# A change to a kernel

A Trainium2 kernel in Tile for eight cores. Each change is traced through the code before it is run; then its result is given, and at the end why.

## The inputs

From the reference program:

~~~python
kernel_name = 'mk_flamingo_gated_d1_seqx_r4_1cbab5'
~~~

The reference program's inputs, by name, type and shape, before any split over the cores:

~~~text
x: bfloat16 [2, 1024, 256]
ctx_1024: bfloat16 [2, 64, 256]
g_xattn: bfloat16 [1]
g_ffn: bfloat16 [1]
L0_xattn_Wq: bfloat16 [256, 1024]
L0_xattn_Wk: bfloat16 [256, 1024]
L0_xattn_Wv: bfloat16 [256, 1024]
L0_xattn_Wo: bfloat16 [1024, 256]
L0_xattn_bo: bfloat16 [256]
L0_ffn_gate_w: bfloat16 [256, 8]
L0_ffn_w1: bfloat16 [8, 256, 1024]
L0_ffn_b1: bfloat16 [8, 1024]
L0_ffn_w2: bfloat16 [8, 1024, 256]
L0_ffn_b2: bfloat16 [8, 256]
~~~

## The kernel

This version passes the check below.

~~~python
from contextlib import ExitStack
from concourse import mybir
import concourse.bass as bass
from concourse.libnrt import CoreAddress, get_dma_mask_from_physical, logical_to_physical_core_id
from concourse.masks import make_identity
BF = mybir.dt.bfloat16
F32 = mybir.dt.float32
U32 = mybir.dt.uint32
AF = mybir.ActivationFunctionType
ALU = mybir.AluOpType
AX = mybir.AxisListType
WF = 640
def input_shard_spec():
    return {"x": ("core_a", ("core_b", "hbm"), None), "ctx_1024": ("core_a", None, None)}
def nth_engine(mask, n):
    return [1 << i for i in range(16) if mask >> i & 1][n]
def kernel(tc, ins, outs):
    nc = tc.nc
    V, S, P, T = nc.vector, nc.scalar, nc.gpsimd, nc.tensor
    with (
        tc.sbuf_pool(name="sb", bufs=1) as sb,
        tc.psum_pool(name="ps", bufs=5) as ps,
        tc.psum_pool(name="po", bufs=1) as po,
        nc.allow_low_precision(reason="bf16 probabilities and residual"),
        tc.manual_schedule(),
        ExitStack() as stack,
    ):
        n_ps = [0]
        def bank(dt=F32):
            n_ps[0] += 1
            return ps.tile([128, 512 if dt == F32 else 1024], dt, tag="bank", name=f"bank{n_ps[0]}")
        def tile(shape, dt, name):
            return sb.tile(shape, dt, name=name)
        xt = tile([128, 2, 256], BF, "xt")
        ctx = tile([64, 256], BF, "ctx")
        wq = tile([128, 2, 1024], BF, "wq")
        wk = tile([128, 2, 1024], BF, "wk")
        wv = tile([128, 2, 1024], BF, "wv")
        wo = tile([128, 8, 256], BF, "wo")
        qsrc = ins["L0_xattn_Wq"].rearrange("(c p) f -> p c f", p=128)
        S.preload_act_table_set("natural_log_exp_and_others")
        nc.sync.dma_start(out=xt[:], in_=ins["x"].rearrange("o (t p) d -> p (o t) d", p=128))
        gx = tile([128, 2], BF, "gx")
        nc.sync.dma_start(out=wk[:], in_=ins["L0_xattn_Wk"].rearrange("(c p) f -> p c f", p=128))
        nc.sync.dma_start(out=ctx[:], in_=ins["ctx_1024"].rearrange("o k d -> (o k) d"))
        nc.sync.dma_start(out=wq[:, :, 0:512], in_=qsrc[:, :, 0:512])
        nc.sync.dma_start(out=wq[:, :, 512:1024], in_=qsrc[:, :, 512:1024])
        nc.sync.dma_start(out=gx[:, 0:1], in_=ins["g_xattn"][:].unsqueeze(0).broadcast_to([128, 1]))
        bo = tile([1, 256], BF, "bo")
        nc.sync.dma_start(out=bo[:], in_=ins["L0_xattn_bo"][:].unsqueeze(0))
        nc.sync.dma_start(out=wv[:], in_=ins["L0_xattn_Wv"].rearrange("(c p) f -> p c f", p=128))
        nc.sync.dma_start(out=wo[:], in_=ins["L0_xattn_Wo"].rearrange("(c p) f -> p c f", p=128))
        nc.sync.dma_start(out=gx[:, 1:2], in_=ins["g_ffn"][:].unsqueeze(0).broadcast_to([128, 1]))
        cw1 = tile([128, 2], F32, "cw1")
        gate = tile([128, 2, 8], BF, "gate")
        nc.sync.dma_start(out=gate[:], in_=ins["L0_ffn_gate_w"].rearrange("(c p) e -> p c e", p=128))
        b1r = tile([64, 128], BF, "b1r")
        nc.sync.dma_start(out=b1r[:], in_=ins["L0_ffn_b1"].rearrange("e (j p) -> (e j) p", p=128))
        w1p = tile([128, 8, 2, WF], BF, "w1p")
        for e in range(8):
            nc.sync.dma_start(
                out=w1p[:, e], in_=ins["L0_ffn_w1"][e].rearrange("(c p) f -> p c f", p=128)[:, :, 0:WF]
            )
        warm = tile([128, 512], BF, "warm")
        V.memset(warm[:], 0.0)
        ones = tile([128, 128], BF, "ones")
        V.memset(ones[:], 1.0)
        onesf = tile([128, 128], F32, "onesf")
        V.memset(onesf[:], 1.0)
        eps = tile([128, 1], F32, "eps")
        V.memset(eps[:], 1e-5)
        ind2 = tile([128, 2], BF, "ind2")
        V.memset(ind2[:], 0.0)
        V.memset(ind2[0:64, 0:1], 1.0)
        V.memset(ind2[64:128, 1:2], 1.0)
        onesq = tile([128, 128], BF, "onesq")
        V.memset(onesq[:], 1.0 / 256.0)
        mone = tile([128, 2], F32, "mone")
        V.memset(mone[:], -1.0)
        ident = tile([128, 128], BF, "ident")
        make_identity(nc, ident[:])
        pieces = [(0, slice(0, 256)), (1, slice(0, 160)), (1, slice(160, 256))]
        yall = [tile([128, 7, 256], BF, f"yall{t}") for t in range(2)]
        for piece in yall:
            P.memset(piece[:], 0.0)
        lall = tile([1, 4, 8], F32, "lall")
        cc = stack.enter_context(
            tc.collective(
                replica_groups=[list(range(8))], shared_outs=[lall[:, 0:3, :], *(piece[:] for piece in yall)], sems=1 + len(pieces)
            )
        )
        recv = cc.sems
        def dummies(n):
            w = bank()
            for _ in range(n):
                T.matmul(w[:], lhsT=warm[:, 0:128], rhs=warm[:], start=True, stop=True)
        dummies(5)
        st1 = tile([128, 2, 6], F32, "st1")
        mv1 = tile([128, 2, 2], F32, "mv1")
        ln1 = tile([128, 2], F32, "ln1")
        rs1 = tile([128, 2], F32, "rs1")
        xn = tile([128, 2, 256], BF, "xn")
        xnT = tile([128, 2, 256], BF, "xnT")
        for t in range(2):
            V.bn_stats(out=st1[:, t, :], in_=xt[:, t, :])
            V.bn_aggr(out=mv1[:, t, :], in_=st1[:, t, :])
            S.activation(out=ln1[:, t : t + 1], in_=mv1[:, t, 1:2], func=AF.Ln, bias=eps[:])
            S.activation(out=rs1[:, t : t + 1], in_=ln1[:, t : t + 1], func=AF.Exp, scale=-0.5)
        g2 = tile([128, 2], F32, "g2")
        tg = tile([128, 2], F32, "tg")
        tgbo = tile([128, 256], BF, "tgbo")
        P.memset(tgbo[:], 0.0)
        P.memset(cw1[:], 0.0)
        def tanh_gate(i):
            c = slice(i, i + 1)
            P.tensor_scalar(g2[:, c], gx[:, c], 2.0, 80.0, op0=ALU.mult, op1=ALU.min)
            S.activation(out=g2[:, c], in_=g2[:, c], func=AF.Exp)
            P.tensor_scalar(g2[:, c], g2[:, c], 1.0, None, op0=ALU.add)
            P.tensor_tensor(tg[:, c], g2[:, c], mone[:, c], op=ALU.pow)
            P.tensor_scalar(tg[:, c], tg[:, c], -2.0, 1.0, op0=ALU.mult, op1=ALU.add)
        ctxT = tile([128, 2, 64], BF, "ctxT")
        outp = [(0, slice(0, 256)), (1, slice(0, 128)), (1, slice(128, 256))]
        obank = [po.tile([128, 512], F32, tag=f"obank{n}", name=f"obank{n}") for n in range(3)]
        ob = [obank[n][:, 0 : cols.stop - cols.start] for n, (_, cols) in enumerate(outp)]
        def residual(ns=range(3)):
            for n in ns:
                t, cols = outp[n]
                T.matmul(ob[n], lhsT=ident[:], rhs=xt[:, t, cols], start=True, stop=False, skip_group_check=True)
        residual(range(2))
        dummies(2)
        for t in range(2):
            V.tensor_scalar(
                xn[:, t, :], xt[:, t, :], mv1[:, t, 0:1], rs1[:, t : t + 1], op0=ALU.subtract, op1=ALU.mult
            )
        tp = bank(BF)
        for c in range(2):
            T.transpose(tp[:, c * 64 : (c + 1) * 64], ctx[:, c * 128 : (c + 1) * 128], ident[0:64, 0:64])
        S.copy(ctxT[:].rearrange("p c k -> p (c k)"), tp[:, 0:128])
        for t in range(2):
            tp = bank(BF)
            for c in range(2):
                T.transpose(tp[:, c * 128 : (c + 1) * 128], xn[:, t, c * 128 : (c + 1) * 128], ident[:])
            V.tensor_copy(xnT[:, :, t * 128 : (t + 1) * 128], tp[:, 0:256].rearrange("p (c k) -> p c k", c=2))
        def ctx_proj(w):
            b = [bank(), bank()]
            for j in range(8):
                for c in range(2):
                    T.matmul(
                        b[j // 4][:, j % 4 * 64 : (j % 4 + 1) * 64],
                        lhsT=w[:, c, j * 128 : (j + 1) * 128],
                        rhs=ctxT[:, c, :],
                        start=(c == 0),
                        stop=(c == 1),
                    )
            return [x[:, 0:256] for x in b]
        def flat(ap):
            return ap.rearrange("p j k -> p (j k)")
        kT = tile([128, 8, 64], BF, "kT")
        vT = tile([128, 8, 64], BF, "vT")
        kb = ctx_proj(wk)
        S.mul(flat(kT[:, 0:4, :]), kb[0], 0.125)
        V.tensor_scalar(flat(kT[:, 4:8, :]), kb[1], 0.125, None, op0=ALU.mult)
        tanh_gate(0)
        P.tensor_scalar(tgbo[0:1, :], bo[:], tg[0:1, 0:1], None, op0=ALU.mult)
        qT = tile([128, 8, 256], BF, "qT")
        def q_proj(g, copy):
            b = bank()
            for jj in range(2):
                j = 2 * g + jj
                for c in range(2):
                    T.matmul(
                        b[:, jj * 256 : (jj + 1) * 256],
                        lhsT=wq[:, c, j * 128 : (j + 1) * 128],
                        rhs=xnT[:, c, :],
                        start=(c == 0),
                        stop=(c == 1),
                    )
            copy(qT[:, 2 * g : 2 * g + 2, :].rearrange("p j k -> p (j k)"), b[:])
        def tok(t):
            return slice(t * 128, (t + 1) * 128)
        def half(h):
            return slice(h * 64, (h + 1) * 64)
        nmx = tile([128, 2, 2, 2, 4], BF, "nmx")
        rcx = tile([128, 2, 2, 2, 2, 2], BF, "rcx")
        et = tile([128, 2, 2, 2, 256], BF, "et")
        pT = tile([128, 2, 2, 2, 256], BF, "pT")
        vwo = tile([128, 2, 2, 2, 256], BF, "vwo")
        sT = {}
        def row_max(u, b):
            for t in range(2):
                for jj in range(4):
                    for par in range(2):
                        T.matmul(
                            b[par][:, (t * 4 + jj) * 64 : (t * 4 + jj + 1) * 64],
                            lhsT=qT[half(par), 4 * u + jj, tok(t)],
                            rhs=kT[half(par), 4 * u + jj, :],
                            start=True,
                            stop=True,
                        )
            for par in range(2):
                V.tensor_reduce(
                    out=nmx[:, par, u].rearrange("p t j -> p (t j)"),
                    in_=b[par][:].rearrange("p (h k) -> p h k", h=8),
                    axis=AX.X,
                    op=ALU.max,
                    negate=True,
                )
        def scores_T(u, b):
            sT[u] = b
            for i in range(2):
                for s in range(2):
                    j = 4 * u + 2 * s + i
                    for par in range(2):
                        T.matmul(
                            b[s][half(par ^ s), i * 256 : (i + 1) * 256],
                            lhsT=kT[half(par), j, :],
                            rhs=qT[half(par), j, :],
                            start=(i == 0),
                            stop=True,
                            skip_group_check=True,
                        )
        wide = tile([128, 2, 2, 2, 2, 64], BF, "wide")
        def widen(columns):
            for s in range(2):
                for pos in range(2):
                    V.tensor_copy(
                        wide[:, s, :, :, pos, :], columns(s, pos).unsqueeze(3).broadcast_to([128, 2, 2, 64])
                    )
        def subtract_max(u):
            b = sT[u]
            widen(lambda s, pos: nmx[:, pos ^ s, u, :, 2 * s : 2 * s + 2].rearrange("p t i -> p i t"))
            for s in range(2):
                for i in range(2):
                    for t in range(2):
                        T.matmul(
                            b[s][:, i * 256 + t * 128 : i * 256 + t * 128 + 128],
                            lhsT=wide[:, s, i, t].rearrange("p h k -> p (h k)"),
                            rhs=ident[:],
                            start=False,
                            stop=True,
                            skip_group_check=True,
                        )
        def exps(u):
            b = sT[u]
            for s in range(2):
                S.activation(out=et[:, u, s].rearrange("p i k -> p (i k)"), in_=b[s][:], func=AF.Exp)
        def sums(u, b):
            for s in range(2):
                for t in range(2):
                    for i in range(2):
                        n = (s * 2 + t) * 2 + i
                        T.matmul(
                            b[:, 2 * n : 2 * n + 2], lhsT=et[:, u, s, i, tok(t)], rhs=ind2[:], start=True, stop=True
                        )
            return b
        def reciprocals(u, b):
            V.reciprocal(rcx[:, u].rearrange("p s t i h -> p (s t i h)"), b[:, 0:16])
        def spread(u, b):
            for s in range(2):
                for i in range(2):
                    for t in range(2):
                        n = (s * 2 + i) * 2 + t
                        for h in range(2):
                            for pos in range(2):
                                T.transpose(
                                    b[h][half(pos), n * 64 : (n + 1) * 64],
                                    rcx[half(h), u, s, t, i, pos : pos + 1].broadcast_to([64, 64]),
                                    ident[half(h), half(h)],
                                )
        def all_probs(u, b):
            widen(lambda s, pos: rcx[:, u, s, :, :, pos].rearrange("p t i -> p i t"))
            for s in range(2):
                for i in range(2):
                    for t in range(2):
                        n = (s * 2 + i) * 2 + t
                        T.transpose(
                            b[:, n * 128 : (n + 1) * 128], wide[:, s, i, t].rearrange("p h k -> p (h k)"), ident[:]
                        )
            V.tensor_tensor(
                pT[:, u].rearrange("p s i k -> p (s i k)"), et[:, u].rearrange("p s i k -> p (s i k)"), b[:], op=ALU.mult
            )
        def probs(u, h, b):
            def of(x):
                return x[:, u].rearrange("p s i (t h k) -> p (s i t) h k", t=2, h=2)[:, :, h, :]
            V.tensor_tensor(of(pT), of(et), b[h][:, 0:512].rearrange("p (n k) -> p n k", k=64), op=ALU.mult)
        def vwo_half(u, copies):
            b = [bank(), bank()]
            for i in range(2):
                for s in range(2):
                    j = 4 * u + 2 * s + i
                    for par in range(2):
                        T.matmul(
                            b[s][half(par ^ s), i * 256 : (i + 1) * 256],
                            lhsT=vT[half(par), j, :],
                            rhs=wo[half(par), j, :],
                            start=True,
                            stop=True,
                        )
            for s in range(2):
                if copies[s] is not None:
                    copies[s](vwo[:, u, s].rearrange("p i k -> p (i k)"), b[s][:])
        tc.mark_branch_hint_location("redo", 0)
        q_proj(0, V.tensor_copy)
        q_proj(1, S.copy)
        q_proj(2, S.copy)
        q_proj(3, V.tensor_copy)
        scores_T(0, [bank(), bank()])
        exps(0)
        vb = ctx_proj(wv)
        for i in range(2):
            V.tensor_scalar(flat(vT[:, 4 * i : 4 * i + 4, :]), vb[i], tg[:, 0:1], None, op0=ALU.mult)
        scores_T(1, [bank(), bank()])
        exps(1)
        def out_bias(ns=range(3)):
            for n in ns:
                t, cols = outp[n]
                T.matmul(ob[n], lhsT=ones[:], rhs=tgbo[:, cols], start=False, stop=False, skip_group_check=True)
        def attn_out(n, u):
            t, cols = outp[n]
            for s in range(2):
                for i in range(2):
                    T.matmul(
                        ob[n],
                        lhsT=pT[:, u, s, i, tok(t)],
                        rhs=vwo[:, u, s, i, cols],
                        start=False,
                        stop=(u == 1 and s == 1 and i == 1),
                        skip_group_check=True,
                    )
        reciprocals(0, sums(0, obank[2][:, 0:16]))
        out_bias(range(2))
        vwo_half(0, (S.copy, S.copy))
        sp0 = [bank(BF), bank(BF)]
        spread(0, sp0)
        s1 = sums(1, obank[2][:, 32:48])
        probs(0, 0, sp0)
        reciprocals(1, s1)
        probs(0, 1, sp0)
        clamped = tile([128, 32], BF, "clamped")
        unsafe = tile([128, 32], BF, "unsafe")
        every = rcx[:].rearrange("p u s t i h -> p (u s t i h)")
        V.tensor_scalar(clamped[:], every, 1e-30, 1e30, op0=ALU.max, op1=ALU.min)
        V.tensor_tensor(unsafe[:], clamped[:], every, op=ALU.not_equal)
        vwo_half(1, (S.copy, S.copy))
        sp1 = [bank(BF), bank(BF)]
        spread(1, sp1)
        count = bank()
        attn_out(0, 0)
        flag = tile([1, 1], U32, "flag")
        some = tile([1, 1], F32, "some")
        T.matmul(count[:, 0:32], lhsT=onesq[:], rhs=unsafe[:], start=True, stop=True)
        probs(1, 0, sp1)
        probs(1, 1, sp1)
        V.tensor_reduce(out=some[:], in_=count[0:1, 0:32], axis=AX.X, op=ALU.max)
        V.tensor_scalar(flag[:], some[:], 0.0, None, op0=ALU.is_gt)
        tanh_gate(1)
        attn_out(1, 0)
        residual(range(2, 3))
        out_bias(range(2, 3))
        attn_out(2, 0)
        for c in range(2):
            T.matmul(count[:, 32:40], lhsT=onesq[:], rhs=gate[:, c, :], start=(c == 0), stop=(c == 1))
        gatec = tile([128, 2, 8], BF, "gatec")
        V.tensor_tensor(gatec[:], gate[:], count[:, 32:40].unsqueeze(1).broadcast_to([128, 2, 8]), op=ALU.subtract)
        attn_out(0, 1)
        spare = [bank() for _ in range(4)] + [bank(BF)]
        redo = nc.values_load(
            flag[:],
            min_val=0,
            max_val=1,
            skip_runtime_bounds_check_because="a comparison gives 0 or 1",
        )
        with tc.If(redo != 0, label="redo"):
            for u in range(2):
                row_max(u, spare[0:2])
                scores_T(u, spare[2:4])
                subtract_max(u)
                exps(u)
                reciprocals(u, sums(u, spare[0]))
                all_probs(u, spare[4])
            residual()
            out_bias()
            for n in range(3):
                attn_out(n, 0)
            attn_out(0, 1)
        attn_out(1, 1)
        attn_out(2, 1)
        x2 = tile([128, 2, 256], BF, "x2")
        st2 = tile([128, 3, 6], F32, "st2")
        mv2 = tile([128, 2, 2], F32, "mv2")
        ln2 = tile([128, 2], F32, "ln2")
        rs2 = tile([128, 2], F32, "rs2")
        fill = []
        def fillers(a, b, n=512):
            w = bank()
            fill[:] = [w]
            for e in range(a, b):
                T.matmul(w[:, 0:n], lhsT=w1p[:, e, 0, 0:128], rhs=warm[:, 0:n], start=True, stop=True)
        x2n = tile([128, 2, 256], BF, "x2n")
        x2nT = tile([128, 2, 256], BF, "x2nT")
        def transposed(src, t, dst, copy):
            tp = bank(BF)
            for c in range(2):
                T.transpose(tp[:, c * 128 : (c + 1) * 128], src[:, t, c * 128 : (c + 1) * 128], ident[:])
            copy(dst[:, :, tok(t)], tp[:, 0:256].rearrange("p (c k) -> p c k", c=2))
        def ln2_apply(t):
            V.tensor_scalar(
                x2n[:, t, :], x2[:, t, :], mv2[:, t, 0:1], rs2[:, t : t + 1], op0=ALU.subtract, op1=ALU.mult
            )
        x2T = tile([128, 2, 256], BF, "x2T")
        z = tile([128, 2, 8], F32, "z")
        zb = bank()
        def logits(t):
            for c in range(2):
                T.matmul(
                    zb[:, t * 8 : t * 8 + 8], lhsT=x2T[:, c, tok(t)], rhs=gatec[:, c, :], start=(c == 0), stop=(c == 1)
                )
        S.copy(x2[:, 0, :], ob[0])
        V.bn_stats(out=st2[:, 0, :], in_=ob[0])
        S.copy(x2[:, 1, 0:128], ob[1])
        S.copy(x2[:, 1, 128:256], ob[2])
        V.bn_stats(out=st2[:, 1, :], in_=ob[1])
        V.bn_aggr(out=mv2[:, 0, :], in_=st2[:, 0, :])
        V.bn_stats(out=st2[:, 2, :], in_=ob[2])
        transposed(x2, 0, x2T, S.copy)
        V.bn_aggr(out=mv2[:, 1, :], in_=st2[:, 1:3, :])
        transposed(x2, 1, x2T, V.tensor_copy)
        S.activation(out=ln2[:], in_=mv2[:, :, 1], func=AF.Ln, bias=eps[:])
        S.activation(out=rs2[:], in_=ln2[:], func=AF.Exp, scale=-0.5)
        logits(0)
        fillers(0, 1)
        logits(1)
        fillers(1, 2)
        V.tensor_scalar(z[:].rearrange("p t e -> p (t e)"), zb[:, 0:16], 1.0 / 1024.0, None, op0=ALU.mult)
        S.preload_act_table(AF.Gelu)
        lg = bank()
        for t in range(2):
            T.matmul(lg[0:1, 0:8], lhsT=rs2[:, t : t + 1], rhs=z[:, t, :], start=(t == 0), stop=(t == 1))
        fillers(2, 4)
        V.tensor_copy(lall[:, 3, :], lg[0:1, 0:8])
        b2b = tile([128, 8, 256], BF, "b2b")
        V.memset(b2b[0:1, 0, 0:1], 0.0)
        nc.sync.dma_start(out=b2b[:], in_=ins["L0_ffn_b2"][:].unsqueeze(0).broadcast_to([128, 8, 256]))
        ln2_apply(0)
        tp1 = bank(BF)
        T.transpose(tp1[:, 0:64], b1r[:], ident[0:64, 0:64])
        b1T = tile([128, 64], F32, "b1T")
        S.copy(b1T[:], tp1[:, 0:64])
        for arm in tc.SwitchCoreId([mybir.EngineType.Pool], n=128):
            rank = arm.logical % 8
            sends = []
            for slot in range(3):
                peer = rank // 4 * 4 + (rank - 1 - slot) % 4
                phys = logical_to_physical_core_id(arm.logical - rank + peer, arm.node_id_4)
                mask = get_dma_mask_from_physical(arm.pa.phys, phys)
                sends.append(
                    bass.RemoteDMATransfer(
                        dma_engine_mask=nth_engine(mask, slot),
                        srcs=[lall[:, 3, :]],
                        dsts=[
                            bass.Dst(
                                lall[:, slot, :],
                                rid=arm.pa.rid,
                                pnc=CoreAddress.from_physical(phys).pnc,
                                write_sem=recv[0].sem,
                            )
                        ],
                        alu_op=bass.HOSTGEN_ALU_COPY,
                    )
                )
            cc.remote_dma_fused(sends)
        cc.wait_inc(recv[0], 3, acquire=[lall[:, 0:3, :]])
        ln2_apply(1)
        transposed(x2n, 0, x2nT, S.copy)
        transposed(x2n, 1, x2nT, S.copy)
        fillers(4, 7)
        fillers(7, 8, 64)
        logit = tile([1, 8], F32, "logit")
        V.tensor_reduce(out=logit[:], in_=lall[:].rearrange("p r e -> p e r"), axis=AX.X, op=ALU.add)
        top = tile([1, 8], F32, "top")
        V.max(top[:], logit[:])
        idx = tile([1, 8], U32, "idx")
        V.max_index(idx[:], top[:], logit[:])
        def load_idx(eng):
            return nc.values_load_multi_w_load_instructions(
                idx[0:1, 0:2],
                engines=(eng.engine,),
                min_val=0,
                max_val=7,
                skip_runtime_bounds_check_because="max_index over 8 values returns 0..7",
            )[1]
        w1r = tile([128, 2, 2, 1024 - WF], BF, "w1r")
        w2s = tile([128, 2, 8, 256], BF, "w2s")
        es = load_idx(nc.sync)
        def load_w2(k, c):
            nc.sync.dma_start(
                out=w2s[:, k, c],
                in_=ins["L0_ffn_w2"][bass.ds(es[k], 1)].rearrange("o (c p) f -> p (o c) f", p=128)[:, c],
            )
        def load_w1(k):
            nc.sync.dma_start(
                out=w1r[:, k],
                in_=ins["L0_ffn_w1"][bass.ds(es[k], 1)].rearrange("o (c p) f -> p (o c) f", p=128)[:, :, WF:1024],
            )
        for k in range(2):
            load_w1(k)
        load_w2(0, slice(0, 4))
        load_w2(0, slice(4, 8))
        load_w2(1, slice(0, 4))
        load_w2(1, slice(4, 8))
        b1s = tile([128, 2, 8], F32, "b1s")
        ev = load_idx(V)
        for k in range(2):
            V.tensor_copy(b1s[:, k, :], b1T[:, bass.ds(ev[k] * 8, 8)])
        eg = load_idx(P)
        d = tile([1, 1], F32, "d")
        V.tensor_sub(d[:], top[:, 0:1], top[:, 1:2])
        hT = tile([128, 2, 8, 256], BF, "hT")
        ep = load_idx(T)
        cw = tile([128, 2], F32, "cw")
        fused = ((1, (2, 3)), (0, (4, 5)), (0, (6, 7)), (1, (6, 7)))
        def ffn1(k, js):
            fuse = (k, js) in fused
            whole = bank()
            b = [whole[:, 0:256], whole[:, 256:512] if fuse or js[0] != 0 else bank()[:, 0:256]]
            for jj, j in enumerate(js):
                for c in range(2):
                    if j * 128 < WF:
                        w = w1p[:, bass.ds(ep[k], 1), c, j * 128 : (j + 1) * 128].rearrange("p o f -> p (o f)")
                    else:
                        w = w1r[:, k, c, j * 128 - WF : (j + 1) * 128 - WF]
                    T.matmul(b[jj], lhsT=w, rhs=x2nT[:, c, :], start=(c == 0), stop=(c == 1))
            if not fuse:
                for jj, j in enumerate(js):
                    S.activation(
                        out=hT[:, k, j, :], in_=b[jj], func=AF.Gelu, bias=b1s[:, k, j : j + 1]
                    )
            else:
                pre = tile([128, 2, 256], F32, f"pre{k}{js[0]}")
                V.tensor_tensor(
                    pre[:],
                    whole[:].rearrange("p (j k) -> p j k", j=2),
                    b1s[:, k, js[0] : js[0] + 2].unsqueeze(2).broadcast_to([128, 2, 256]),
                    op=ALU.add,
                )
                S.activation(out=hT[:, k, js[0] : js[0] + 2, :], in_=pre[:], func=AF.Gelu)
        th = tile([1, 1], F32, "th")
        for k in range(2):
            for js in ((0, 1), (2, 3)):
                ffn1(k, js)
                if (k, js) == (0, (0, 1)):
                    S.activation(out=th[:], in_=d[:], func=AF.Tanh, scale=0.5)
                if (k, js) == (0, (2, 3)):
                    V.tensor_scalar(cw1[0:1, 0:1], th[:], 0.5, 0.5, op0=ALU.mult, op1=ALU.add)
                    V.tensor_scalar(cw1[0:1, 1:2], th[:], -0.5, 0.5, op0=ALU.mult, op1=ALU.add)
        cb = bank()
        T.matmul(cb[:, 0:2], lhsT=onesf[:], rhs=cw1[:], start=True, stop=True)
        V.tensor_scalar(cw[:], cb[:, 0:2], tg[:, 1:2], None, op0=ALU.mult)
        acc = tile([128, 2, 256], F32, "acc")
        y = [tile([128, 256], BF, f"y{t}") for t in range(2)]
        first = [obank[t][:, 0:256] for t in range(2)]
        b2t = tile([128, 256], BF, "b2t")
        x2b = tile([128, 2, 256], F32, "x2b")
        def weighted_b2():
            def row(k):
                return b2b[:, bass.ds(eg[k], 1), :].rearrange("p o f -> p (o f)")
            P.tensor_scalar(b2t[:], row(1), cw[:, 1:2], None, op0=ALU.mult)
            for t in range(2):
                P.tensor_tensor(x2b[:, t, :], x2[:, t, :], b2t[:], op=ALU.add)
        def add_b2(t):
            row = b2b[:, bass.ds(ev[0], 1), :].rearrange("p o f -> p (o f)")
            V.scalar_tensor_tensor(x2b[:, t, :], row, cw[:, 0:1], x2b[:, t, :], op0=ALU.mult, op1=ALU.add)
        def ffn2_first(t, js):
            for j in js:
                T.matmul(
                    first[t],
                    lhsT=hT[:, 0, j, tok(t)],
                    rhs=w2s[:, 0, j, :],
                    start=(j == 0),
                    stop=(j == 7),
                    skip_group_check=True,
                )
        second = {}
        def ffn2_second(i, js=range(8)):
            t, cols = pieces[i]
            if 0 in js:
                second[i] = bank()[:, 0 : cols.stop - cols.start]
            b = second[i]
            for j in js:
                T.matmul(b, lhsT=hT[:, 1, j, tok(t)], rhs=w2s[:, 1, j, cols], start=(j == 0), stop=(j == 7), skip_group_check=True)
            if 7 in js:
                V.scalar_tensor_tensor(y[t][:, cols], b, cw[:, 1:2], acc[:, t, cols], op0=ALU.mult, op1=ALU.add)
        weighted_b2()
        ffn1(1, (4,))
        ffn1(0, (4, 5))
        ffn1(0, (6, 7))
        ffn1(1, (5,))
        ffn1(1, (6, 7))
        def accumulate(t):
            V.scalar_tensor_tensor(acc[:, t, :], first[t], cw[:, 0:1], x2b[:, t, :], op0=ALU.mult, op1=ALU.add)
        add_b2(0)
        add_b2(1)
        ffn2_first(0, range(6))
        ffn2_first(1, range(1))
        ffn2_first(0, range(6, 8))
        accumulate(0)
        ffn2_second(0, range(4))
        ffn2_first(1, range(1, 2))
        ffn2_second(0, range(4, 8))
        ffn2_first(1, range(2, 8))
        accumulate(1)
        ffn2_second(1)
        ffn2_second(2)
        for arm in tc.SwitchCoreId([mybir.EngineType.Pool], n=128):
            rank = arm.logical % 8
            root = logical_to_physical_core_id(arm.logical - rank, arm.node_id_4)
            if rank:
                to = CoreAddress.from_physical(root)
                for i, (t, cols) in enumerate(pieces):
                    cc.remote_dma(
                        yall[t][:, rank - 1, cols],
                        y[t][:, cols],
                        remote_sem=recv[1 + i],
                        pid=to.pnc,
                        routing_id=arm.pa.rid,
                        dma_engine_mask=get_dma_mask_from_physical(arm.pa.phys, root),
                    )
            else:
                peers = [logical_to_physical_core_id(arm.logical + r, arm.node_id_4) for r in range(1, 8)]
                n_inc = sum(get_dma_mask_from_physical(p, arm.pa.phys).bit_count() for p in peers)
                for i, (t, cols) in enumerate(pieces):
                    cc.wait_inc(recv[1 + i], n_inc, acquire=[yall[t][:, :, cols]])
        odst = outs[0].rearrange("b (r t p) d -> p (b r) t d", p=128, t=2)
        for t in range(2):
            S.dma_start(out=odst[:, 0, t, :], in_=y[t][:])
        for t in range(2):
            nc.sync.dma_start(out=odst[:, 1:8, t, :], in_=yall[t][:])
~~~

## The check

Each version is built for the chip and then run in the instruction-level simulator with its race detector on. The run must end, and the outputs must be finite and agree with the reference within bounds. A version can fail by a data race, a semaphore race, a deadlock, NaN or inf, wrong values, a read of memory that it has not written, or a refusal by the build. The simulator fills memory that was never written with NaN and refuses most reads of bytes that still belong to an earlier tile. Tile gives a tile its slot at its first write; tiles of one tag take their slots in the order in which the code first writes them, while other ready work may be reordered; a deadlock over slots is found when the kernel is built.

## Change 1, to the kernel above

~~~diff
--- before.py
+++ after.py
@@ -38,11 +38,11 @@
         wv = tile([128, 2, 1024], BF, "wv")
         wo = tile([128, 8, 256], BF, "wo")
         qsrc = ins["L0_xattn_Wq"].rearrange("(c p) f -> p c f", p=128)
+        P.dma_start(out=ctx[:], in_=ins["ctx_1024"].rearrange("o k d -> (o k) d"))
         S.preload_act_table_set("natural_log_exp_and_others")
         nc.sync.dma_start(out=xt[:], in_=ins["x"].rearrange("o (t p) d -> p (o t) d", p=128))
         gx = tile([128, 2], BF, "gx")
         nc.sync.dma_start(out=wk[:], in_=ins["L0_xattn_Wk"].rearrange("(c p) f -> p c f", p=128))
-        nc.sync.dma_start(out=ctx[:], in_=ins["ctx_1024"].rearrange("o k d -> (o k) d"))
         nc.sync.dma_start(out=wq[:, :, 0:512], in_=qsrc[:, :, 0:512])
         nc.sync.dma_start(out=wq[:, :, 512:1024], in_=qsrc[:, :, 512:1024])
         nc.sync.dma_start(out=gx[:, 0:1], in_=ins["g_xattn"][:].unsqueeze(0).broadcast_to([128, 1]))
@@ -101,11 +101,6 @@
         rs1 = tile([128, 2], F32, "rs1")
         xn = tile([128, 2, 256], BF, "xn")
         xnT = tile([128, 2, 256], BF, "xnT")
-        for t in range(2):
-            V.bn_stats(out=st1[:, t, :], in_=xt[:, t, :])
-            V.bn_aggr(out=mv1[:, t, :], in_=st1[:, t, :])
-            S.activation(out=ln1[:, t : t + 1], in_=mv1[:, t, 1:2], func=AF.Ln, bias=eps[:])
-            S.activation(out=rs1[:, t : t + 1], in_=ln1[:, t : t + 1], func=AF.Exp, scale=-0.5)
         g2 = tile([128, 2], F32, "g2")
         tg = tile([128, 2], F32, "tg")
         tgbo = tile([128, 256], BF, "tgbo")
@@ -127,23 +122,31 @@
                 t, cols = outp[n]
                 T.matmul(ob[n], lhsT=ident[:], rhs=xt[:, t, cols], start=True, stop=False, skip_group_check=True)
         residual(range(2))
+        cp = bank(BF)
+        for c in range(2):
+            T.transpose(cp[:, c * 64 : (c + 1) * 64], ctx[:, c * 128 : (c + 1) * 128], ident[0:64, 0:64])
+        for t in range(2):
+            V.bn_stats(out=st1[:, t, :], in_=xt[:, t, :])
+            V.bn_aggr(out=mv1[:, t, :], in_=st1[:, t, :])
+            S.activation(out=ln1[:, t : t + 1], in_=mv1[:, t, 1:2], func=AF.Ln, bias=eps[:])
+            S.activation(out=rs1[:, t : t + 1], in_=ln1[:, t : t + 1], func=AF.Exp, scale=-0.5)
+            if t == 0:
+                S.copy(ctxT[:].rearrange("p c k -> p (c k)"), cp[:, 0:128])
         dummies(2)
         for t in range(2):
             V.tensor_scalar(
                 xn[:, t, :], xt[:, t, :], mv1[:, t, 0:1], rs1[:, t : t + 1], op0=ALU.subtract, op1=ALU.mult
             )
-        tp = bank(BF)
-        for c in range(2):
-            T.transpose(tp[:, c * 64 : (c + 1) * 64], ctx[:, c * 128 : (c + 1) * 128], ident[0:64, 0:64])
-        S.copy(ctxT[:].rearrange("p c k -> p (c k)"), tp[:, 0:128])
-        for t in range(2):
+        def xn_transposed(t):
             tp = bank(BF)
             for c in range(2):
                 T.transpose(tp[:, c * 128 : (c + 1) * 128], xn[:, t, c * 128 : (c + 1) * 128], ident[:])
             V.tensor_copy(xnT[:, :, t * 128 : (t + 1) * 128], tp[:, 0:256].rearrange("p (c k) -> p c k", c=2))
-        def ctx_proj(w):
+        def ctx_proj(w, between=lambda: None):
             b = [bank(), bank()]
             for j in range(8):
+                if j == 4:
+                    between()
                 for c in range(2):
                     T.matmul(
                         b[j // 4][:, j % 4 * 64 : (j % 4 + 1) * 64],
@@ -157,24 +160,26 @@
             return ap.rearrange("p j k -> p (j k)")
         kT = tile([128, 8, 64], BF, "kT")
         vT = tile([128, 8, 64], BF, "vT")
-        kb = ctx_proj(wk)
+        xn_transposed(0)
+        kb = ctx_proj(wk, lambda: xn_transposed(1))
         S.mul(flat(kT[:, 0:4, :]), kb[0], 0.125)
         V.tensor_scalar(flat(kT[:, 4:8, :]), kb[1], 0.125, None, op0=ALU.mult)
         tanh_gate(0)
         P.tensor_scalar(tgbo[0:1, :], bo[:], tg[0:1, 0:1], None, op0=ALU.mult)
         qT = tile([128, 8, 256], BF, "qT")
-        def q_proj(g, copy):
-            b = bank()
+        def q_tokens(g, b, toks):
             for jj in range(2):
                 j = 2 * g + jj
                 for c in range(2):
                     T.matmul(
-                        b[:, jj * 256 : (jj + 1) * 256],
+                        b[:, jj * 256 + toks.start : jj * 256 + toks.stop],
                         lhsT=wq[:, c, j * 128 : (j + 1) * 128],
-                        rhs=xnT[:, c, :],
+                        rhs=xnT[:, c, toks],
                         start=(c == 0),
                         stop=(c == 1),
+                        skip_group_check=True,
                     )
+        def q_copy(g, b, copy):
             copy(qT[:, 2 * g : 2 * g + 2, :].rearrange("p j k -> p (j k)"), b[:])
         def tok(t):
             return slice(t * 128, (t + 1) * 128)
@@ -300,10 +305,16 @@
                 if copies[s] is not None:
                     copies[s](vwo[:, u, s].rearrange("p i k -> p (i k)"), b[s][:])
         tc.mark_branch_hint_location("redo", 0)
-        q_proj(0, V.tensor_copy)
-        q_proj(1, S.copy)
-        q_proj(2, S.copy)
-        q_proj(3, V.tensor_copy)
+        qb = [bank() for _ in range(2)]
+        for t in range(2):
+            for g in range(2):
+                q_tokens(g, qb[g], tok(t))
+                if t == 1:
+                    q_copy(g, qb[g], (V.tensor_copy, S.copy)[g])
+        for g in range(2, 4):
+            b = bank()
+            q_tokens(g, b, slice(0, 256))
+            q_copy(g, b, (S.copy, V.tensor_copy)[g - 2])
         scores_T(0, [bank(), bank()])
         exps(0)
         vb = ctx_proj(wv)
~~~

### Trace

1. The diff, in order.
 - Hunk 1: the `ctx` load moves from `nc.sync` to the head of the `P` queue. Same tile [64, 256], same source.
 - Hunk 2: the LayerNorm statistics loop (`st1`, `mv1`, `ln1`, `rs1`) leaves its early place.
 - Hunk 3: after `residual(range(2))`, `cp = bank(BF)` takes the context transposes. The statistics loop follows, with the copy of `cp` into `ctxT` between its two trips. The `xn` transposes become `xn_transposed(t)`, and `ctx_proj` gains a `between` hook at `j == 4`.
 - Hunk 4: `xn_transposed(0)` runs before `ctx_proj(wk, ...)` and `xn_transposed(1)` inside it. `q_proj` splits into `q_tokens` and `q_copy`.
 - Hunk 5: `qb` holds two banks, filled token half by token half for g = 0, 1. g = 2, 3 run whole.

2. `P.dma_start(out=ctx[:], ...)`: is it legal, and does anything read `ctx` too early? The Trainium skill on DMA says that plain copies may be issued from GpSimd, with transposing ones barred there; this one only merges `o k` on the DRAM side. The sync queue copied the same source without a cast, so the dtypes are equal. The only readers are the `T.transpose(cp[...], ctx[...], ...)` pair, which reads the `ctx` tile itself. Tile therefore records a read after that write and emits the semaphore. `ctx` has its own name in a pool of `bufs=1` and nothing else writes it. No Pool instruction precedes the DMA, so nothing holds it.

3. Statistics loop: are its inputs ready and its names defined? `st1`, `mv1`, `ln1`, `rs1`, `xn`, `xnT` are made above the removed block and stay. `eps` is memset by `V` before. `ctxT` is made before `outp`, ahead of the copy. Between the old place and the new one there are only Pool memsets, definitions and PE work, so the order on `V` does not change. The removed block carried no explicit wait. `xn` still reads `mv1` and `rs1` after both trips have written them.

4. Order on `S`: ln1(0), rs1(0), copy of `cp`, ln1(1), rs1(1). Can the copy close a circle? It waits for the `cp` transposes on PE. In front of those on PE are five dummies and two residual matmuls, needing `warm`, `ident` and `xt`. The transposes need `ctx` and `ident`. None of these needs `S` or the later `V` work. `V` waits for rs1(1) before it can finish `xn`, and PE meets `xn` only at `xn_transposed(0)`, after `cp`. The chain runs one way: DMA, PE, S, V, PE.

5. Contents of `cp`: c = 0 writes columns 0:64, c = 1 writes 64:128, on 128 partitions, from [64, 128] slices with a 64 by 64 identity. The copy reads 0:128. All 128 columns are written. The output is bf16, the runs are unit-step and even in length, so each pair is an aligned word, which the skill's PSUM page requires for narrow transposes.

6. Slots of tag "bank", `bufs=5`, by first write:
 - 1 dummies(5), 2 `cp`, 3 dummies(2), 4 tp for t=0, 5 kb[0]. All five slots are used.
 - 6 is tp for t=1, although `b = [bank(), bank()]` was called earlier: kb[1] is first written only after `between()`. It takes a slot free after the dummies, which have no reader.
 - 7 kb[1] needs a free slot; dummies(2) has no reader, and the reader of `cp` stands on `S` ahead of rs1(1), and `xn` needed rs1(1), so it is done.
 - 8 qb[0] and 9 qb[1] take slots free by then, likely those of 3 (or `cp`) and 4. Number 4 needs V's `xnT` copy for t=0.
 - 10 for g = 2 likely takes the slot of kb[0], read by `S.mul`. 11 for g = 3 likely takes that of tp t=1, read by `V`.
 - 12 and 13, the `scores_T(0)` banks, likely take those of kb[1] and qb[0], both read by `V`.

7. Does any of those readers sit behind something that PE issues later? `S.mul` needs only kb[0] and comes before the Exp of `tanh_gate(0)`. That Exp waits for Pool and the `gx` DMA, not PE. `V` runs tp0 copy, tp1 copy, kT upper half, qb[0] copy, g = 3 copy, in the order PE fills them. The old code wrote eleven banks up to the q projections; the new one also writes eleven (1 + 1 + 1 + 1 + 2 + 1 + 4). From `scores_T(0)` on the sequence is unchanged, including `spare` in the branch.

8. `ctx_proj` with the hook: at j = 0..3 b[0] gets columns 0:256 by closed pairs c = 0, 1. At j = 4 `xn_transposed(1)` writes a different tile, so its clearing of bits touches another bank. Then j = 4..7 fill b[1]. No accumulation is open at the hook. The call for `wv` uses the default lambda, which does nothing.

9. `q_tokens` flags. t = 0, g = 0, jj = 0: columns 0:128, c = 0 with start, c = 1 adds. jj = 1: 256:384 likewise. Then g = 1 in its own bank. t = 1, g = 0: 128:256, then 384:512. Does the start at 128:256 spoil columns 0:128? The skill's PSUM page says `first_mm` clears the bits of the bank and leaves the data; columns 0:128 get no further addition, so their finished sums stay. Every pair c = 0, 1 is adjacent in a bank, and PE matmuls complete in program order.

10. `q_copy` runs only at t = 1, after its bank's last matmul, and reads all 512 columns: the four ranges 0:128, 128:256, 256:384, 384:512 cover them. While `V` reads qb[0], PE writes qb[1] or a further bank, so no two engines share one. `xnT` for tokens 128:256 is written by `xn_transposed(1)` before t = 1 reads it. `(V.tensor_copy, S.copy)[g]` and `[g - 2]` index within two entries. For g = 2, 3 `slice(0, 256)` gives 0:256 and 256:512, the old shape. `qT` receives all four groups. `tok` is defined before the first call.

11. Weighing: no race, unwritten read or slot circle was found. The riskiest new access is the second token half's start into a bank with finished columns; it is closed by `start=(c == 0)` and `stop=(c == 1)` sitting back to back on disjoint columns. The S copy between the statistics is closed by the one-way chain of step 4. The forecast is a pass.

Verdict before the run: it passes the check (chance of passing: 90 in 100).

### Result

The version passed the check.

## Why change 1 passed

A near version was refused by the build:

~~~text
ValueError: I-201 (InstTensorCopy): ins[0], tensor 'bank2_198', is in PSUM, which the Pool engine (nc.gpsimd) cannot read or write, and the compiler refuses it. Issue this instruction on nc.vector or nc.scalar, or give it a tensor in SBUF
~~~

From that version to this one:

~~~diff
--- before.py
+++ after.py
@@ -102,9 +102,4 @@
         xn = tile([128, 2, 256], BF, "xn")
         xnT = tile([128, 2, 256], BF, "xnT")
-        for t in range(2):
-            V.bn_stats(out=st1[:, t, :], in_=xt[:, t, :])
-            V.bn_aggr(out=mv1[:, t, :], in_=st1[:, t, :])
-            S.activation(out=ln1[:, t : t + 1], in_=mv1[:, t, 1:2], func=AF.Ln, bias=eps[:])
-            S.activation(out=rs1[:, t : t + 1], in_=ln1[:, t : t + 1], func=AF.Exp, scale=-0.5)
         g2 = tile([128, 2], F32, "g2")
         tg = tile([128, 2], F32, "tg")
@@ -128,8 +123,14 @@
                 T.matmul(ob[n], lhsT=ident[:], rhs=xt[:, t, cols], start=True, stop=False, skip_group_check=True)
         residual(range(2))
-        tp = bank(BF)
+        cp = bank(BF)
         for c in range(2):
-            T.transpose(tp[:, c * 64 : (c + 1) * 64], ctx[:, c * 128 : (c + 1) * 128], ident[0:64, 0:64])
-        P.tensor_copy(ctxT[:].rearrange("p c k -> p (c k)"), tp[:, 0:128])
+            T.transpose(cp[:, c * 64 : (c + 1) * 64], ctx[:, c * 128 : (c + 1) * 128], ident[0:64, 0:64])
+        for t in range(2):
+            V.bn_stats(out=st1[:, t, :], in_=xt[:, t, :])
+            V.bn_aggr(out=mv1[:, t, :], in_=st1[:, t, :])
+            S.activation(out=ln1[:, t : t + 1], in_=mv1[:, t, 1:2], func=AF.Ln, bias=eps[:])
+            S.activation(out=rs1[:, t : t + 1], in_=ln1[:, t : t + 1], func=AF.Exp, scale=-0.5)
+            if t == 0:
+                S.copy(ctxT[:].rearrange("p c k -> p (c k)"), cp[:, 0:128])
         dummies(2)
         for t in range(2):
~~~

It holds because every moved read keeps its writer ahead of it, and because the new early copy of the context transposes sits on an engine that reaches PSUM.

`cp` is a PSUM bank. `S.copy(ctxT[:].rearrange("p c k -> p (c k)"), cp[:, 0:128])` empties it on the Scalar engine. The near version had `P.tensor_copy(..., tp[:, 0:128])` there, and the build refused it: `ins[0]` is in PSUM, "which the Pool engine (nc.gpsimd) cannot read or write". The message gives the rule, and the Trainium skill's PSUM page states the same. The `P.dma_start` of `ctx` is no such case: it goes from DRAM to SBUF.

The copy stands between the two trips of the statistics loop. It waits for the `cp` transposes, which need `ctx` and `ident` and nothing from `S`, so no circle forms.

The other tight place is `q_tokens`: the second token half starts in a bank that holds finished columns. A start clears bits over the bank, not data, and the c = 0, 1 pairs run back to back, so columns 0:128 and 256:384 keep their sums. No run of an ordering with unfinished pairs is shown.

On a chip. No chip run of this version is shown, and a pass in the simulator leaves that open.

The trace in hindsight. Step 9 decided the q projection, and steps 4 to 7 the copy and the slots. Step 8 is false where it says "No accumulation is open at the hook": `residual(range(2))` left two groups open with `stop=False`, in `ob[0]` and `ob[1]`. They lie in the `po` banks, which the hook does not write, so the result stands. The recounted eleven banks and the column ranges hold.

The gap is engine legality: step 5 checks what `cp` holds and that it is bf16, but no step says that the Scalar engine may read PSUM, where the near version broke. The pass shows that the build found no deadlock over the slots of step 6; for the rest it reaches no further than the simulator.

To carry over. When a change moves a PSUM evacuation to another engine or place, check first that the engine can read PSUM (GpSimd cannot), then that its new queue position needs nothing issued after it.
